# A change to a kernel

A Trainium2 kernel in Tile for eight cores. Each change is traced through the code before it is run; then its result is given, and at the end why.

## The inputs

From the reference program:

~~~python
kernel_name = 'mk_flamingo_gated_d1_seqx_r2_437b8b'
~~~

The reference program's inputs, by name, type and shape, before any split over the cores:

~~~text
x: bfloat16 [8, 1024, 512]
ctx_768: bfloat16 [8, 1024, 384]
g_xattn: bfloat16 [1]
g_ffn: bfloat16 [1]
L0_xattn_Wq: bfloat16 [512, 512]
L0_xattn_Wk: bfloat16 [384, 512]
L0_xattn_Wv: bfloat16 [384, 512]
L0_xattn_Wo: bfloat16 [512, 512]
L0_xattn_bo: bfloat16 [512]
L0_ffn_Wq: bfloat16 [512, 512]
L0_ffn_bq: bfloat16 [512]
L0_ffn_Wk: bfloat16 [512, 512]
L0_ffn_bk: bfloat16 [512]
L0_ffn_Wv: bfloat16 [512, 512]
L0_ffn_bv: bfloat16 [512]
L0_ffn_Wp: bfloat16 [512, 512]
L0_ffn_bp: bfloat16 [512]
L0_ffn_Wr: bfloat16 [15, 512]
L0_ffn_br: bfloat16 [15]
L0_ffn_Ws: bfloat16 [2, 512]
L0_ffn_bs: bfloat16 [2]
L0_ffn_temperature: bfloat16 [16, 1, 1]
L0_ffn_query_embedding: bfloat16 [16, 1, 32]
~~~

## The kernel

This version passes the check below. Parts that the changes do not touch are left out, as marked.

~~~python
from concourse import bass, mybir
from concourse.masks import make_identity
BF = mybir.dt.bfloat16
F32 = mybir.dt.float32
I32 = mybir.dt.int32
AF = mybir.ActivationFunctionType
ALU = mybir.AluOpType
AX = mybir.AxisListType
GROUPS = [list(range(8))]
LN_EPS = 1e-5
F_SHIFT = -28.0
R_LO = 1e-30
R_HI = 1e25
def input_shard_spec():
    allc = ("core_a", "core_b", "hbm")
    return {"x": (allc, None, None), "ctx_768": (allc, None, None)}
def exact_path(tc, ins, out):
    nc = tc.nc
    V, S, T, G, SP = nc.vector, nc.scalar, nc.tensor, nc.gpsimd, nc.sync
    gd = nc.dram_tensor("gath_exact", [8, 128, 4096], BF)
    def bcast(ap, p=128):
        return ap.unsqueeze(0).to_broadcast([p] + list(ap.shape))
    with tc.sbuf_pool(name="ec", bufs=1) as ec, tc.sbuf_pool(name="ew", bufs=2) as ew, \
            tc.psum_pool(name="es", bufs=2) as es, tc.psum_pool(name="et", bufs=1) as et, \
            tc.psum_pool(name="em", bufs=2) as em:
        def load(nm, shape, src, tag=None):
            t = ec.tile(shape, BF, name=nm, tag=tag or nm)
            SP.dma_start(out=t[:], in_=src)
            return t
        def load_w(nm, a):
            return load("e_" + nm, [128, a, 512], ins[nm][:, :].rearrange("(a p) o -> p a o", p=128), tag=f"wl{a}")
        def load_b(nm, ap, n):
            return load("e_" + nm, [128, n], bcast(ap))
        x_sb = load("e_x", [128, 8, 512], ins["x"][0].rearrange("(t p) d -> p t d", p=128))
        c_sb = load("e_c", [128, 8, 384], ins["ctx_768"][0].rearrange("(t p) d -> p t d", p=128))
        ident = ec.tile([128, 128], BF, name="e_id")
        make_identity(nc, ident[:])
        nhalf = ec.tile([128, 16], F32, name="e_nh")
        V.memset(nhalf[:], -0.5)
        g2 = ec.tile([128, 2], BF, name="e_g2")
        SP.dma_start(out=g2[:, 0:1], in_=bcast(ins["g_xattn"][:]))
        SP.dma_start(out=g2[:, 1:2], in_=bcast(ins["g_ffn"][:]))
        tg = ec.tile([128, 2], F32, name="e_tg")
# ... lines 44 to 48 left out
        sp = ec.tile([128, 16], F32, name="e_sp")
# ... lines 50 to 54 left out
        def tpose(dst, srcs, p=128):
            pt = et.tile([128, 8, 128], BF, name="e_tp")
            for i, s in enumerate(srcs):
                T.transpose(pt[:, i, 0:p], s, ident[0:p, 0:p])
            V.tensor_copy(dst, pt[:, 0:len(srcs), 0:p])
        def rows_T(dst, src, n):
            for t in range(8):
                tpose(dst[:, :, t * 128:(t + 1) * 128], [src[:, t, i * 128:(i + 1) * 128] for i in range(n)])
        def norm_T(dst, src):
            for t in range(8):
                st = ew.tile([128, 6], F32, name="e_st")
                mv = ew.tile([128, 2], F32, name="e_mv")
                V.bn_stats(st[:], src[:, t, :])
                V.bn_aggr(mv[:], st[:])
                rs = ew.tile([128, 1], F32, name="e_rs")
                G.tensor_scalar(rs[:], mv[:, 1:2], 1.0, LN_EPS, op0=ALU.mult, op1=ALU.add)
                G.tensor_tensor(rs[:], rs[:], nhalf[:, 0:1], op=ALU.pow)
                xn = ew.tile([128, 512], BF, name="e_xn")
                V.tensor_scalar(xn[:], src[:, t, :], mv[:, 0:1], rs[:], op0=ALU.subtract, op1=ALU.mult)
                tpose(dst[:, :, t * 128:(t + 1) * 128], [xn[:, i * 128:(i + 1) * 128] for i in range(4)])
        def cols(dst, w, n, src):
            for ct in range(4):
                for c in range(2):
                    p = em.tile([128, 512], F32, name="e_pj")
                    for i in range(n):
                        T.matmul(p[:], w[:, i, ct * 128:(ct + 1) * 128], src[:, i, c * 512:(c + 1) * 512],
                                 start=i == 0, stop=i == n - 1)
                    V.tensor_copy(dst[:, ct, c * 512:(c + 1) * 512], p[:])
        def rows(src, w, n, evac):
            for t in range(8):
                p = em.tile([128, 512], F32, name="e_pj")
                for i in range(n):
                    T.matmul(p[:], src[:, i, t * 128:(t + 1) * 128], w[:, i, :], start=i == 0, stop=i == n - 1)
                evac(t, p)
        def attend(dst, qT, kT, v, nh, hd, scale):
            for t in range(8):
                for h in range(nh):
                    r0, ct = (h * hd) % 128, (h * hd) // 128
                    s = es.tile([128, 1024], F32, name="e_s")
# ... lines 94 to 96 left out
                    nb = ew.tile([128, 1], F32, name="e_nb")
                    V.tensor_reduce(nb[:], s[:], axis=AX.X, op=ALU.max)
                    V.tensor_scalar(nb[:], nb[:], -scale, None, op0=ALU.mult)
                    p = ew.tile([128, 1024], BF, name="e_p")
                    sm = ew.tile([128, 1], F32, name="e_sm")
                    S.activation(p[:], s[:], AF.Exp, bias=nb[:], scale=scale, accum_out=sm[:])
                    V.reciprocal(sm[:], sm[:])
                    pT = ew.tile([128, 8, 128], BF, name="e_pT")
                    tpose(pT[:], [p[:, k * 128:(k + 1) * 128] for k in range(8)])
                    o = em.tile([128, 512], F32, name="e_pj")
# ... lines 107 to 109 left out
        cT = ec.tile([128, 3, 1024], BF, name="e_cT")
        xT = ec.tile([128, 4, 1024], BF, name="e_xT")
        qT = ec.tile([128, 4, 1024], BF, name="e_qT")
        kT = ec.tile([128, 4, 1024], BF, name="e_kT")
        v = ec.tile([128, 8, 512], BF, name="e_v")
        o = ec.tile([128, 8, 512], BF, name="e_o")
        x2 = ec.tile([128, 8, 512], F32, name="e_x2")
# ... lines 117 to 124 left out
        def add_x(t, p):
            V.tensor_tensor(x2[:, t, :], p[:], bo[:], op=ALU.add)
            V.scalar_tensor_tensor(x2[:, t, :], x2[:, t, :], tg[:, 0:1], x_sb[:, t, :], op0=ALU.mult, op1=ALU.add)
        rows(xT, load_w("L0_xattn_Wo", 4), 4, add_x)
        norm_T(xT, x2)
        def load_wT(nm):
            w = load_w(nm, 4)
            wT = ec.tile([128, 4, 512], BF, name="e_wT", tag="wT")
            for it in range(4):
                tpose(wT[:, it, :].rearrange("p (a o) -> p a o", a=4), [w[:, a, it * 128:(it + 1) * 128] for a in range(4)])
            return wT
        bias = {n: load_b(f"L0_ffn_{n}", ins[f"L0_ffn_{n}"][:], 512) for n in ("bq", "bk", "bv", "bp")}
        qe = load_b("L0_ffn_query_embedding", ins["L0_ffn_query_embedding"][:, 0, :].flatten(), 512)
        def heads(ap):
            return ap.rearrange("p (h d) -> p h d", d=32)
        def q_row(t, p):
            q = ew.tile([128, 512], F32, name="e_q")
            V.tensor_tensor(q[:], p[:], bias["bq"][:], op=ALU.add)
            sq = ew.tile([128, 512], F32, name="e_sq")
            V.tensor_tensor(sq[:], q[:], q[:], op=ALU.mult)
            n = ew.tile([128, 16], F32, name="e_n")
            V.tensor_reduce(n[:], heads(sq[:]), axis=AX.X, op=ALU.add)
            G.tensor_tensor(n[:], n[:], nhalf[:], op=ALU.pow)
            V.tensor_tensor(heads(q[:]), heads(q[:]), n[:].unsqueeze(2).to_broadcast([128, 16, 32]), op=ALU.mult)
            V.tensor_tensor(o[:, t, :], q[:], qe[:], op=ALU.add)
        rows(xT, load_wT("L0_ffn_Wq"), 4, q_row)
        rows_T(qT, o, 4)
        def k_row(t, p):
            q = ew.tile([128, 512], F32, name="e_q")
            V.tensor_tensor(q[:], p[:], bias["bk"][:], op=ALU.add)
            V.tensor_tensor(heads(o[:, t, :]), heads(q[:]), sp[:].unsqueeze(2).to_broadcast([128, 16, 32]), op=ALU.mult)
# ... lines 156 to 160 left out
        wrs = ec.tile([17, 512], BF, name="e_wrs")
        SP.dma_start(out=wrs[0:15, :], in_=ins["L0_ffn_Wr"][:, :])
        SP.dma_start(out=wrs[15:17, :], in_=ins["L0_ffn_Ws"][:, :])
        brs = ec.tile([128, 17], BF, name="e_brs")
        SP.dma_start(out=brs[:, 0:15], in_=bcast(ins["L0_ffn_br"][:]))
        SP.dma_start(out=brs[:, 15:17], in_=bcast(ins["L0_ffn_bs"][:]))
        wrsT = ec.tile([128, 4, 17], BF, name="e_wrsT")
        tpose(wrsT[:], [wrs[:, i * 128:(i + 1) * 128] for i in range(4)], 17)
        g = ec.tile([128, 8], F32, name="e_g")
        def gate(t, p):
            l = ew.tile([128, 17], F32, name="e_l")
            V.tensor_tensor(l[:], p[:, 0:17], brs[:], op=ALU.add)
            m8 = ew.tile([128, 8], F32, name="e_m8")
            V.max(m8[:], l[:, 0:15])
            m2 = ew.tile([128, 1], F32, name="e_m2")
            V.tensor_reduce(m2[:], l[:, 15:17], axis=AX.X, op=ALU.max)
            e = ew.tile([128, 20], F32, name="e_e")
# ... lines 178 to 181 left out
            sm = ew.tile([128, 3], F32, name="e_s3")
# ... lines 183 to 186 left out
            sw = ew.tile([128, 2], F32, name="e_sw")
            V.tensor_scalar(sw[:], e[:, 18:20], sm[:, 1:2], None, op0=ALU.mult)
            a = ew.tile([128, 2], F32, name="e_a")
            V.tensor_tensor(a[:, 0:1], sm[:, 2:3], sm[:, 0:1], op=ALU.mult)
            V.scalar_tensor_tensor(a[:, 0:1], a[:, 0:1], 3.0, sw[:, 1:2], op0=ALU.mult, op1=ALU.mult)
            V.tensor_reduce(a[:, 1:2], sw[:], axis=AX.X, op=ALU.add)
            V.scalar_tensor_tensor(a[:, 0:1], a[:, 1:2], sw[:, 0:1], a[:, 0:1], op0=ALU.mult, op1=ALU.add)
            V.tensor_scalar(g[:, t:t + 1], a[:, 0:1], 2.0, None, op0=ALU.mult)
        for t in range(8):
            p = em.tile([128, 512], F32, name="e_pj")
# ... lines 197 to 199 left out
        def fin(t, p):
            q = ew.tile([128, 512], F32, name="e_q")
            V.scalar_tensor_tensor(q[:], p[:], g[:, t:t + 1], bias["bp"][:], op0=ALU.mult, op1=ALU.add)
            V.scalar_tensor_tensor(o[:, t, :], q[:], tg[:, 1:2], x2[:, t, :], op0=ALU.mult, op1=ALU.add)
        rows(xT, load_wT("L0_ffn_Wp"), 4, fin)
        with tc.collective(replica_groups=GROUPS, shared_outs=[gd[:, :, :]], sems=1) as cc:
# ... lines 206 to 212 left out
def kernel(tc, ins, outs):
    nc = tc.nc
    out = outs[0]
    with tc.sbuf_pool(name="fl", bufs=1) as fl:
        bad = main_path(tc, ins, out, fl)
    with tc.If(bad != 0):
        exact_path(tc, ins, out)
def main_path(tc, ins, out, fl):
    nc = tc.nc
    V, S, T, G, SP = nc.vector, nc.scalar, nc.tensor, nc.gpsimd, nc.sync
    x_d = ins["x"][0]
    c_d = ins["ctx_768"][0]
    from contextlib import ExitStack
    with ExitStack() as es:
        cst = es.enter_context(tc.sbuf_pool(name="cst", bufs=1))
        wk = es.enter_context(tc.sbuf_pool(name="wk", bufs=2))
        pp = es.enter_context(tc.sbuf_pool(name="pp", bufs=10))
        ps = es.enter_context(tc.psum_pool(name="ps", bufs=1))
        ring = {"s": [0, 2], "ax": [6, 4], "af": [4], "mm": [7, 5]}
        turn = {"s": 0, "ax": 0, "af": 0, "mm": 0}
        def bank(kind, shape, dt):
            r = ring[kind]
            b = r[turn[kind] % len(r)]
            turn[kind] += 1
            n = "x".join(str(v) for v in shape[1:]) + ("b" if dt == BF else "")
            nm = f"{kind}{b}_{n}"
            return ps.tile(shape, dt, name=nm, tag=nm, offset=b * 2048)
        x_sb = cst.tile([128, 8, 512], BF, name="x_sb", tag="G0")
        x2 = cst.tile([128, 8, 512], F32, name="x2")
        c_sb = cst.tile([128, 8, 384], BF, name="c_sb", tag="A")
        cT = cst.tile([128, 3, 1024], BF, name="cT", tag="Y")
        xnT = cst.tile([128, 4, 1024], BF, name="xnT", tag="G1")
        wq = cst.tile([128, 4, 512], BF, name="wq", tag="B")
        wkk = cst.tile([128, 3, 512], BF, name="wkk")
        wv = cst.tile([128, 3, 512], BF, name="wv")
        wo = cst.tile([128, 4, 512], BF, name="wo")
        qT = cst.tile([128, 4, 1024], BF, name="qT", tag="G2")
        kT = cst.tile([128, 4, 1024], BF, name="kT", tag="G3")
        vx = cst.tile([128, 8, 8, 66], BF, name="vx")
        fkT = cst.tile([128, 4, 1024], BF, name="fkT")
        vf = cst.tile([128, 8, 16, 34], BF, name="vf")
        wT = [cst.tile([128, 4, 512], BF, name=f"wT{i}") for i in range(4)]
        wrsT = cst.tile([128, 4, 17], BF, name="wrsT")
        wrs = cst.tile([17, 512], BF, name="wrs")
        ident = cst.tile([128, 128], BF, name="ident")
        ones = cst.tile([128, 128], BF, name="ones")
        bo_b = cst.tile([128, 512], BF, name="bo_b")
        bq_b = cst.tile([128, 512], BF, name="bq_b")
        bv_b = cst.tile([128, 512], BF, name="bv_b")
        bp_b = cst.tile([128, 512], BF, name="bp_b")
        qe_b = cst.tile([128, 512], BF, name="qe_b")
        brs_b = cst.tile([128, 17], BF, name="brs_b")
        bk_c = cst.tile([128, 4], BF, name="bk_c")
        bk_f = cst.tile([128, 4], F32, name="bk_f")
        tm_r = cst.tile([128, 16], BF, name="tm_r")
        spk = cst.tile([128, 4], F32, name="spk")
        sp1 = cst.tile([128, 16], F32, name="sp1")
        bps = cst.tile([128, 512], F32, name="bps")
        bos = cst.tile([128, 512], F32, name="bos")
        g2 = cst.tile([128, 2], BF, name="g2")
        tg = cst.tile([128, 2], F32, name="tg")
        nhalf = cst.tile([128, 4], F32, name="nhalf")
        rr = cst.tile([128, 192], F32, name="rr")
        rx = rr[:, 0:64].rearrange("p (c a q h) -> p c a q h", c=4, a=4, q=2)
        rf = rr[:, 64:192].rearrange("p (c a q h) -> p c a q h", c=4, a=4, q=2)
        def bcast(ap, p=128):
            return ap.unsqueeze(0).to_broadcast([p] + list(ap.shape))
        SP.dma_start(out=x_sb[:, 0, :], in_=x_d[0:128, :])
        S.dma_start(out=x_sb[:, 1, :], in_=x_d[128:256, :])
        SP.dma_start(out=tm_r[:], in_=bcast(ins["L0_ffn_temperature"][:, 0, 0]))
        S.dma_start(out=c_sb[:, 0:2, :], in_=c_d[0:256, :].rearrange("(t p) c -> p t c", p=128))
        SP.dma_start(out=g2[:, 0:1], in_=bcast(ins["g_xattn"][:]))
        SP.dma_start(out=g2[:, 1:2], in_=bcast(ins["g_ffn"][:]))
        SP.dma_start(out=c_sb[:, 2:4, :], in_=c_d[256:512, :].rearrange("(t p) c -> p t c", p=128))
        S.dma_start(out=wkk[:], in_=ins["L0_xattn_Wk"][:, :].rearrange("(a p) o -> p a o", p=128))
        SP.dma_start(out=wq[:], in_=ins["L0_xattn_Wq"][:, :].rearrange("(a p) o -> p a o", p=128))
        SP.dma_start(out=c_sb[:, 4:8, :], in_=c_d[512:1024, :].rearrange("(t p) c -> p t c", p=128))
        SP.dma_start(out=wv[:], in_=ins["L0_xattn_Wv"][:, :].rearrange("(a p) o -> p a o", p=128))
        SP.dma_start(out=x_sb[:, 2:4, :], in_=x_d[256:512, :].rearrange("(t p) c -> p t c", p=128))
        wraw = []
        def load_raw(nm):
            w = wk.tile([128, 4, 512], BF, name="wraw", bufs=2)
            SP.dma_start(out=w[:], in_=ins[nm][:, :].rearrange("(a p) i -> p a i", p=128))
            wraw.append(w)
        load_raw("L0_ffn_Wk")
        load_raw("L0_ffn_Wq")
        SP.dma_start(out=wo[:], in_=ins["L0_xattn_Wo"][:, :].rearrange("(a p) o -> p a o", p=128))
        SP.dma_start(out=bo_b[:], in_=bcast(ins["L0_xattn_bo"][:]))
        with nc.allow_non_contiguous_dma(reason="tiny per-partition parameters"):
            SP.dma_start(out=bk_c[:], in_=ins["L0_ffn_bk"][:].rearrange("(t p) -> p t", p=128))
        SP.dma_start(out=bp_b[:], in_=bcast(ins["L0_ffn_bp"][:]))
        SP.dma_start(out=x_sb[:, 4:8, :], in_=x_d[512:1024, :].rearrange("(t p) c -> p t c", p=128))
        SP.dma_start(out=bq_b[:], in_=bcast(ins["L0_ffn_bq"][:]))
        SP.dma_start(out=qe_b[:], in_=bcast(ins["L0_ffn_query_embedding"][:, 0, :].flatten()))
        SP.dma_start(out=bv_b[:], in_=bcast(ins["L0_ffn_bv"][:]))
        SP.dma_start(out=wrs[0:15, :], in_=ins["L0_ffn_Wr"][:, :])
        SP.dma_start(out=wrs[15:17, :], in_=ins["L0_ffn_Ws"][:, :])
        SP.dma_start(out=brs_b[:, 0:15], in_=bcast(ins["L0_ffn_br"][:]))
        SP.dma_start(out=brs_b[:, 15:17], in_=bcast(ins["L0_ffn_bs"][:]))
        load_raw("L0_ffn_Wv")
        load_raw("L0_ffn_Wp")
        make_identity(nc, ident[:])
        V.memset(nhalf[:], -0.5)
        V.memset(ones[:], 1.0)
        G.memset(vx[:, :, :, 64:65], 1.0)
        G.memset(vf[:, :, :, 32:33], 1.0)
        def transpose4(dst, srcs, eng=None):
            n = len(srcs)
            p = bank("mm", [128, 4, 128], BF)
            for i, s in enumerate(srcs):
                T.transpose(p[:, i, :], s, ident[:])
            if eng is S:
                S.copy(dst, p[:, 0:n, :])
            else:
                V.tensor_copy(dst, p[:, 0:n, :])
        xn = {}
        def ln_a(src, c, key):
            mv = wk.tile([128, 2, 2], F32, name="mv", bufs=3)
            rs = wk.tile([128, 2], F32, name="rs", bufs=3)
            for i in range(2):
                st = wk.tile([128, 6], F32, name="st", bufs=4)
                V.bn_stats(st[:], src[:, 2 * c + i, :])
                V.bn_aggr(mv[:, i, :], st[:])
            G.tensor_scalar(rs[:], mv[:, :, 1], 1.0, LN_EPS, op0=ALU.mult, op1=ALU.add)
            G.tensor_tensor(rs[:], rs[:], nhalf[:, 0:2], op=ALU.pow)
            xn[(key, c)] = (mv, rs)
        def ln_b(src, c, key):
            mv, rs = xn.pop((key, c))
            for i in range(2):
                v = wk.tile([128, 512], BF, name="xn", bufs=4)
                V.tensor_scalar(v[:], src[:, 2 * c + i, :], mv[:, i, 0:1], rs[:, i:i + 1], op0=ALU.subtract, op1=ALU.mult)
                xn[(key, c, i)] = v
        def ln_c(dst, c, i, key):
            v = xn.pop((key, c, i))
            t = 2 * c + i
            transpose4(dst[:, :, t * 128:(t + 1) * 128], [v[:, k * 128:(k + 1) * 128] for k in range(4)])
        def x_lna(c):
            ln_a(x_sb, c, "x")
        def x_lnb(c):
            ln_b(x_sb, c, "x")
        def x_lnc(c):
            for i in range(2):
                ln_c(xnT, c, i, "x")
        def x_res(t):
            G.tensor_tensor(x2[:, t, :], x_sb[:, t, :], bos[:], op=ALU.add)
        def ctx_tile(t, eng=None):
            transpose4(cT[:, :, t * 128:(t + 1) * 128], [c_sb[:, t, i * 128:(i + 1) * 128] for i in range(3)], eng)
        def x_q(ct0, n, c, eng=None):
            p = bank("mm", [128, 2, 256], F32)
            for j in range(n):
                ct = ct0 + j
                for i in range(4):
                    T.matmul(p[:, j, :], wq[:, i, ct * 128:(ct + 1) * 128], xnT[:, i, c * 256:(c + 1) * 256],
                             start=i == 0, stop=i == 3, skip_group_check=True)
            (S.copy if eng is S else V.tensor_copy)(qT[:, ct0:ct0 + n, c * 256:(c + 1) * 256], p[:, 0:n, :])
        def x_k(ct, c, eng=None):
            p = bank("mm", [128, 512], F32)
            for i in range(3):
                T.matmul(p[:], wkk[:, i, ct * 128:(ct + 1) * 128], cT[:, i, c * 512:(c + 1) * 512],
                         start=i == 0, stop=i == 2)
            (S.copy if eng is S else V.tensor_copy)(kT[:, ct, c * 512:(c + 1) * 512], p[:])
        def x_v(t, eng=None):
            p = bank("mm", [128, 512], F32)
            for i in range(3):
                T.matmul(p[:], cT[:, i, t * 128:(t + 1) * 128], wv[:, i, :], start=i == 0, stop=i == 2)
            (S.copy if eng is S else V.tensor_copy)(vx[:, t, :, 0:64], p[:].rearrange("p (h d) -> p h d", d=64))
        def w_transpose(wi, it):
            transpose4(wT[wi][:, it, :].rearrange("p (a o) -> p a o", a=4),
                       [wraw[(0, 2, 1, 3)[wi]][:, ot, it * 128:(it + 1) * 128] for ot in range(4)])
        def wrs_transpose():
            p = bank("mm", [128, 4, 18], BF)
            for i in range(4):
                T.transpose(p[:, i, 0:17], wrs[:, i * 128:(i + 1) * 128], ident[0:17, 0:17])
            V.tensor_copy(wrsT[:], p[:, :, 0:17])
        P = {}
        acc = {}
        osb = {}
        late = {}
        def x_s(c, pr, kp):
            s = bank("s", [128, 2, 2, 256], F32)
            for k in range(2):
                for j in range(2):
                    kt = 2 * kp + k
                    T.matmul(s[:, j, k, :], kT[64 * j:64 * j + 64, pr, kt * 128:(kt + 1) * 128],
                             qT[64 * j:64 * j + 64, pr, c * 256:(c + 1) * 256],
                             start=True, stop=True, skip_group_check=True)
            p = pp.tile([128, 2, 2, 256], BF, name="p")
            S.activation(p[:], s[:], AF.Exp, scale=64 ** -0.5)
            P[("x", c, pr, kp)] = p
        def x_av(c, pr, kp):
            p = P.pop(("x", c, pr, kp))
            if kp == 0:
                acc["x"] = bank("ax", [128, 2, 2, 65], F32)
                if pr == 0:
                    osb[("x", c)] = wk.tile([128, 2, 512], BF, name="osx")
# ... lines 408 to 419 left out
        def f_s(c, Q, kp, us):
            ss = {u: bank("s", [128, 2, 2, 256], F32) for u in us}
            for k in range(2):
                for u in us:
                    for h in range(2):
                        j, kt = 2 * u + h, 2 * kp + k
                        T.matmul(ss[u][:, h, k, :], fkT[32 * j:32 * j + 32, Q, kt * 128:(kt + 1) * 128],
                                 late["fqT"][32 * j:32 * j + 32, Q, c * 256:(c + 1) * 256],
                                 start=True, stop=True, skip_group_check=True, tile_position=(32 * j, 0))
            for u in us:
                p = pp.tile([128, 2, 2, 256], BF, name="p")
                S.activation(p[:], ss[u][:], AF.Exp, bias=F_SHIFT)
                P[("f", c, Q, kp, u)] = p
        def f_av(c, Q, kp, u):
            split = c < 2
            p = P.pop(("f", c, Q, kp, u))
            first, last = split or kp == 0, split or kp == 3
            if first and u == 0:
                acc["f"] = bank("af", [128, 2, 4, 33], F32)
                if Q == 0 and kp == 0:
                    osb[("f", c)] = wk.tile([128, 2, 512], BF, name="osf")
                    if c == 0:
                        late["part"] = cst.tile([128, 2, 4, 264], F32, name="part", tag="B")
# ... lines 443 to 450 left out
            if last and u == 1:
                src = a[:]
                if split:
                    pv = late["part"][:, c, Q].rearrange("p (q h d) -> p q h d", q=2, h=4)
                    if kp == 0:
                        V.tensor_copy(pv, a[:])
                    else:
                        V.tensor_tensor(pv, pv, a[:], op=ALU.add)
                    src = pv
                if kp == 3:
                    r = rf[:, c, Q]
                    V.reciprocal(r, src[:, :, :, 32])
                    V.tensor_tensor(osb[("f", c)][:, :, Q * 128:(Q + 1) * 128].rearrange("p q (h d) -> p q h d", d=32),
                                    src[:, :, :, 0:32], r.unsqueeze(3).to_broadcast([128, 2, 4, 32]), op=ALU.mult)
        oT = {}
        def xp1(t):
            o = osb[("x", t // 2)]
            oT[t] = wk.tile([128, 4, 128], BF, name="oT", bufs=3)
            transpose4(oT[t][:], [o[:, t % 2, i * 128:(i + 1) * 128] for i in range(4)])
        def xp2(t):
            p = bank("mm", [128, 512], F32)
            o = oT.pop(t)
            for i in range(4):
                T.matmul(p[:], o[:, i, :], wo[:, i, :], start=i == 0, stop=i == 3)
            V.scalar_tensor_tensor(x2[:, t, :], p[:], tg[:, 0:1], x2[:, t, :], op0=ALU.mult, op1=ALU.add)
        def y_lna(c):
            ln_a(x2, c, "y")
        def y_lnb(c):
            ln_b(x2, c, "y")
        def xp3(t):
            if t == 0:
                late["ynT"] = cst.tile([128, 4, 1024], BF, name="ynT", tag="Y")
            ln_c(late["ynT"], t // 2, t % 2, "y")
        def x_bp(t):
            G.tensor_tensor(x2[:, t, :], x2[:, t, :], bps[:], op=ALU.add)
        def f_k(cp, c):
            p = bank("mm", [128, 2, 256], F32)
            for j in range(2):
                ct = 2 * cp + j
                for i in range(4):
                    T.matmul(p[:, j, :], wT[0][:, i, ct * 128:(ct + 1) * 128], late["ynT"][:, i, c * 256:(c + 1) * 256],
                             start=i == 0, stop=i == 3, skip_group_check=True)
            for j in range(2):
                ct = 2 * cp + j
                V.tensor_scalar(fkT[:, ct, c * 256:(c + 1) * 256], p[:, j, :], bk_f[:, ct:ct + 1], spk[:, ct:ct + 1],
                                op0=ALU.add, op1=ALU.mult)
        def f_v(t):
            p = bank("mm", [128, 512], F32)
            for i in range(4):
                T.matmul(p[:], late["ynT"][:, i, t * 128:(t + 1) * 128], wT[1][:, i, :], start=i == 0, stop=i == 3)
            V.tensor_tensor(vf[:, t, :, 0:32], p[:].rearrange("p (h d) -> p h d", d=32),
                            bv_b[:].rearrange("p (h d) -> p h d", d=32), op=ALU.add)
        qrow = {}
        def f_q1(t):
            c, i = t // 2, t % 2
            if i == 0:
                qrow[c] = [wk.tile([128, 2, 512], F32, name="qr", bufs=1), wk.tile([128, 32], F32, name="qs")]
            qr, qs = qrow[c]
            p = bank("mm", [128, 512], F32)
            for k in range(4):
                T.matmul(p[:], late["ynT"][:, k, t * 128:(t + 1) * 128], wT[2][:, k, :], start=k == 0, stop=k == 3)
            V.tensor_tensor(qr[:, i, :], p[:], bq_b[:], op=ALU.add)
            sq = wk.tile([128, 512], F32, name="sq", bufs=3)
            G.tensor_tensor(sq[:], qr[:, i, :], qr[:, i, :], op=ALU.mult)
            qrow[(c, i, "sq")] = sq
        def f_q1b(t):
            c, i = t // 2, t % 2
            qs, sq = qrow[c][1], qrow.pop((c, i, "sq"))
            V.tensor_reduce(qs[:, i * 16:(i + 1) * 16], sq[:].rearrange("p (h d) -> p h d", d=32), axis=AX.X, op=ALU.add)
        def f_q2(c):
            qr, a = qrow[c]
            y = wk.tile([128, 32], F32, name="qy")
            u = wk.tile([128, 32], F32, name="qu")
            h = wk.tile([128, 32], F32, name="qh")
            V.tensor_scalar(u[:].bitcast(I32), a[:].bitcast(I32), 1, None, op0=ALU.logical_shift_right)
            V.tensor_scalar(y[:].bitcast(I32), u[:].bitcast(I32), -1.0, float(0x5F3759DF), op0=ALU.mult, op1=ALU.add)
            V.tensor_scalar(h[:], a[:], -0.5, None, op0=ALU.mult)
            for _ in range(3):
                V.tensor_tensor(u[:], y[:], y[:], op=ALU.mult)
                V.tensor_tensor(u[:], u[:], h[:], op=ALU.mult)
                V.scalar_tensor_tensor(y[:], u[:], 1.5, y[:], op0=ALU.add, op1=ALU.mult)
            for i in range(2):
                m = wk.tile([128, 512], F32, name="sq", bufs=3)
                G.tensor_tensor(m[:].rearrange("p (h d) -> p h d", d=32), qr[:, i, :].rearrange("p (h d) -> p h d", d=32),
                                y[:, i * 16:(i + 1) * 16].unsqueeze(2).to_broadcast([128, 16, 32]), op=ALU.mult)
                qb = wk.tile([128, 512], BF, name="qb", bufs=4)
                G.tensor_tensor(qb[:], m[:], qe_b[:], op=ALU.add)
                qrow[(c, i)] = qb
        def f_q3(t):
            qb = qrow.pop((t // 2, t % 2))
            if t == 0:
                late["fqT"] = cst.tile([128, 4, 1024], BF, name="fqT", tag="A")
            transpose4(late["fqT"][:, :, t * 128:(t + 1) * 128], [qb[:, k * 128:(k + 1) * 128] for k in range(4)])
        hT = {}
        def fp0(c, Q):
            if Q == 0:
                hT[c] = wk.tile([128, 2, 4, 128], BF, name="hT")
            p = bank("mm", [128, 4, 128], BF)
            for i in range(2):
                T.transpose(p[:, i, :], osb[("f", c)][:, i, Q * 128:(Q + 1) * 128], ident[:])
            V.tensor_copy(hT[c][:, :, Q, :], p[:, 0:2, :])
        gt = {}
        def fp1(c):
# ... lines 554 to 559 left out
            ls = wk.tile([128, n, 17], F32, name="ls")
            V.tensor_tensor(ls[:], lg[:], brs_b[:].unsqueeze(1).to_broadcast([128, n, 17]), op=ALU.add)
            e = wk.tile([128, n, 20], F32, name="e")
            m8 = wk.tile([128, n, 8], F32, name="m8")
            m2 = wk.tile([128, n], F32, name="m2")
# ... lines 565 to 570 left out
            gt[c] = e
        def fp1e(c):
            S.activation(gt[c][:], gt[c][:], AF.Exp)
        def fp2(c):
            n = 2
            e = gt[c]
            sm = wk.tile([128, n, 3], F32, name="sm")
# ... lines 578 to 580 left out
            rc = wk.tile([128, n, 2], F32, name="rc")
            V.reciprocal(rc[:], sm[:, :, 0:2])
            sw = wk.tile([128, n, 2], F32, name="sw")
            V.tensor_tensor(sw[:], e[:, :, 18:20], rc[:, :, 1:2].to_broadcast([128, n, 2]), op=ALU.mult)
            g = wk.tile([128, n], F32, name="g")
            gs = wk.tile([128, n], F32, name="gs")
# ... lines 587 to 593 left out
            gt[("res", c)] = wk.tile([128, 2, 512], BF, name="res")
        def fp3(c, i):
            p = bank("mm", [128, 512], F32)
            for k in range(4):
                T.matmul(p[:], hT[c][:, i, k, :], wT[3][:, k, :], start=k == 0, stop=k == 3)
            V.scalar_tensor_tensor(gt[("res", c)][:, i, :], p[:], gt[c][:, i:i + 1], x2[:, 2 * c + i, :],
                                   op0=ALU.mult, op1=ALU.add)
        def send(c, i):
            t = 2 * c + i
            gd = cst.tile([128, 8, 512], BF, name=f"gd{t}", tag=f"G{t % 4}")
            with tc.collective(replica_groups=GROUPS, shared_outs=[gd[:]], sems=1) as cc:
                (recv,) = cc.sems
                inc = cc.remote_dma_broadcast_einops(gd[:], gt[("res", c)][:, i, :], remote_sem=recv,
                                                     repeat="R p f -> S p R f")
                cc.wait_inc(recv, inc, acquire=[gd[:]])
            SP.dma_start(out=out[:, t * 128:(t + 1) * 128, :].rearrange("r p d -> p r d"), in_=gd[:])
        cnt = fl.tile([128, 3], F32, name="cnt")
        cntb = fl.tile([128, 1], BF, name="cntb")
        okm = fl.tile([128, 192], F32, name="okm")
        flag = fl.tile([128, 1], I32, name="flag")
        flags = fl.tile([128, 8, 1], I32, name="flags")
        fsum = fl.tile([128, 1], I32, name="fsum")
        def in_range(lo, hi, k):
            V.tensor_scalar(okm[:, lo:hi], rr[:, lo:hi], R_LO, None, op0=ALU.is_ge)
            V.scalar_tensor_tensor(okm[:, lo:hi], rr[:, lo:hi], R_HI, okm[:, lo:hi], op0=ALU.is_le, op1=ALU.mult)
            V.tensor_reduce(cnt[:, k:k + 1], okm[:, lo:hi], axis=AX.X, op=ALU.add)
        def share_flag():
            V.tensor_tensor(cntb[:], cnt[:, 0:1], cnt[:, 1:2], op=ALU.add)
            p = bank("mm", [128, 1], F32)
            T.matmul(p[:], ones[:], cntb[:], start=True, stop=True)
            V.tensor_scalar(flag[:], p[:], float(128 * 192) - 0.5, None, op0=ALU.is_lt)
            with tc.collective(replica_groups=GROUPS, shared_outs=[flags[:]], sems=1) as cc:
                (recv,) = cc.sems
                inc = cc.remote_dma_broadcast_einops(flags[:], flag[:], remote_sem=recv, repeat="R p f -> S p R f")
                cc.wait_inc(recv, inc, acquire=[flags[:]])
            V.tensor_reduce(fsum[:], flags[:, :, 0], axis=AX.X, op=ALU.max)
        def params():
            V.scalar_tensor_tensor(sp1[:], tm_r[:], -1.0, tm_r[:], op0=ALU.mult, op1=ALU.min)
            S.activation(sp1[:], sp1[:], AF.Exp)
            S.activation(sp1[:], sp1[:], AF.Ln, bias=1.0)
            S.activation(tg[:], g2[:], AF.Exp, scale=2.0)
        def params2():
            V.scalar_tensor_tensor(sp1[:], tm_r[:], 0.0, sp1[:], op0=ALU.max, op1=ALU.add)
            for g in range(4):
                V.tensor_scalar(spk[32 * g:32 * g + 32, :],
                                sp1[32 * g:32 * g + 32, :].rearrange("p (t g) -> p t g", g=4)[:, :, g],
                                32.0 ** -0.5, None, op0=ALU.mult)
            V.tensor_copy(bk_f[:], bk_c[:])
            V.tensor_scalar(tg[:], tg[:], 1.0, None, op0=ALU.add)
            V.reciprocal(tg[:], tg[:])
            V.tensor_scalar(tg[:], tg[:], -2.0, 1.0, op0=ALU.mult, op1=ALU.add)
        def scaled_biases():
            V.tensor_scalar(bos[:], bo_b[:], tg[:, 0:1], None, op0=ALU.mult)
            V.tensor_scalar(bps[:], bp_b[:], tg[:, 1:2], None, op0=ALU.mult)
        xs = [(c, pr, kp) for c in range(4) for pr in range(4) for kp in range(4)]
        fu = [(c, Q, kp, u) for c, kps in ((0, (0,)), (0, (1,)), (1, (0,)), (1, (1,)))
              for kp in kps for Q in range(4) for u in range(2)]
        units = [("x",) + v for v in xs[:32]]
        for i in range(32):
            units.append(("x",) + xs[32 + i])
            units.append(("f",) + fu[i])
        quads = [(c, Q, kp) for kp in (2, 3) for c in range(2) for Q in range(4)]
        quads += [(c, Q, kp) for c in range(2, 4) for Q in range(4) for kp in range(4)]
        bgx, bgf = {}, {}
        def at(i, *tasks):
            bgx.setdefault(i, []).extend(tasks)
        def af(i, *tasks):
            bgf.setdefault(i, []).extend(tasks)
        at(0, (ctx_tile, 4, S), (ctx_tile, 5, S), (x_q, 1, 1, 0), (ctx_tile, 6, S), (ctx_tile, 7, S), (x_k, 0, 1, S))
        at(1, (x_k, 1, 0, S), (x_v, 0))
        at(2, (x_v, 1), (x_v, 2, S), (x_q, 2, 2, 0))
        at(3, (x_k, 1, 1, S), (x_v, 3))
        at(4, (x_v, 4), (x_k, 2, 0, S))
        at(5, (x_v, 5, S), (x_v, 6), (params2,))
        at(6, (x_k, 2, 1, S), (x_v, 7), (x_lna, 1))
        at(7, (x_lnb, 1), (x_k, 3, 0, S), (scaled_biases,))
        at(8, (x_lnc, 1), (x_res, 0), (x_res, 1))
        at(9, (x_k, 3, 1, S))
        at(10, (x_q, 0, 2, 1))
        at(12, (x_q, 2, 2, 1))
        for it in range(4):
            at(11 + it, (w_transpose, 0, it))
            at(14 + it, (w_transpose, 2, it))
            at(26 + it, (w_transpose, 1, it))
            af(9 + it, (w_transpose, 3, it))
        af(13, (wrs_transpose,))
        at(14, (x_res, 2)); at(16, (x_res, 3)); at(32, (x_res, 4)); at(34, (x_res, 5)); at(52, (x_res, 6)); at(54, (x_res, 7))
        at(22, (x_lna, 2)); at(24, (x_lnb, 2)); at(25, (x_lnc, 2)); at(27, (x_q, 0, 2, 2)); at(29, (x_q, 2, 2, 2))
        at(23, (x_lna, 3)); at(26, (x_lnb, 3)); at(28, (x_lnc, 3)); at(30, (x_q, 0, 2, 3)); at(32, (x_q, 2, 2, 3))
        for c, b, add in ((0, 18, at), (1, 34, at), (2, 65, at), (3, 0, af)):
            h = 1 if add is at else 0
            add(b, (xp1, 2 * c), (xp1, 2 * c + 1))
            add(b + 1, (xp2, 2 * c))
            add(b + 1 + h, (xp2, 2 * c + 1), (y_lna, c))
            add(b + 2 + 2 * h, (y_lnb, c))
            add(b + 3 + 2 * h, (xp3, 2 * c), (xp3, 2 * c + 1))
            add(b + 4 + 3 * h, (f_k, 0, c))
            add(b + 4 + 4 * h, (f_k, 1, c))
            add(b + 6 + 5 * h, (x_bp, 2 * c))
            add(b + 7 + 5 * h, (x_bp, 2 * c + 1))
        def q_tasks(add, b, c, g):
            add(b, (f_q1, 2 * c))
            add(b + g, (f_q1, 2 * c + 1))
            add(b + 2 * g, (f_q1b, 2 * c))
            add(b + 3 * g, (f_q1b, 2 * c + 1), (f_q2, c))
            add(b + 6 * g, (f_q3, 2 * c), (f_q3, 2 * c + 1))
        q_tasks(at, 24, 0, 1)
        q_tasks(at, 54, 1, 1)
        q_tasks(af, 5, 2, 1)
        q_tasks(af, 18, 3, 1)
        at(31, (f_v, 0)); at(32, (f_v, 1)); at(45, (f_v, 2)); at(47, (f_v, 3))
        at(78, (f_v, 4)); at(80, (f_v, 5)); af(5, (f_v, 6)); af(6, (f_v, 7))
        def post_tasks(b, c):
            af(b, (fp1, c)); af(b + 1, (fp1e, c)); af(b + 2, (fp2, c))
            af(b + 3, (fp3, c, 0)); af(b + 4, (fp3, c, 1), (send, c, 0)); af(b + 5, (send, c, 1))
        post_tasks(15, 0)
        post_tasks(22, 1)
        post_tasks(35, 2)
        af(40, (in_range, 0, 160, 0))
        EP = mybir.EngineType
        with tc.manual_schedule(engines={EP.PE, EP.Activation, EP.DVE, EP.Pool}):
            x_lna(0)
            params()
            ctx_tile(0, S)
            ctx_tile(1, S)
            x_lnb(0)
            ctx_tile(2, S)
            ctx_tile(3, S)
            x_lnc(0)
            x_k(0, 0, S)
            x_q(0, 1, 0)
            def score(n):
                un = units[n]
                if un[0] == "x":
                    x_s(*un[1:])
                else:
                    f_s(un[1], un[2], un[3], (un[4],))
            pend = []
            def do_av():
                un = pend.pop(0)
                (x_av if un[0] == "x" else f_av)(*un[1:])
            score(0)
            for i, un in enumerate(units):
                if i == 32:
                    ring["ax"] = [6]
                if i + 1 < len(units):
                    score(i + 1)
                pend.append(un)
                if len(pend) > 1 and i >= 6:
                    do_av()
                if len(pend) > 1 and i >= 9:
                    do_av()
                for fn, *a in bgx.get(i, []):
                    fn(*a)
            while pend:
                do_av()
            ring.update(s=[0, 2, 4], af=[6], mm=[7])
            f_s(*quads[0], (0, 1))
            for i, st in enumerate(quads):
                if i + 1 < len(quads):
                    f_s(*quads[i + 1], (0, 1))
                pend += [("f",) + st + (u,) for u in range(2)]
                if len(pend) > 2:
                    do_av()
                    do_av()
                    pc, pQ, pk = quads[i - 1]
                    if pk == 3:
                        bgf.setdefault(i + 1, []).insert(0, (fp0, pc, pQ))
                for fn, *a in bgf.get(i, []):
                    fn(*a)
            ring.update(mm=[7, 0, 1, 2, 3])
            while pend:
                do_av()
            fp0(3, 3)
            fp1(3)
            in_range(160, 192, 1)
            share_flag()
            fp1e(3)
            fp2(3)
            for i in range(2):
                fp3(3, i)
                send(3, i)
        bad = nc.values_load(fsum[0:1, 0:1], min_val=0, max_val=1)
    return bad
~~~

## The check

Each version is built for the chip and then run in the instruction-level simulator with its race detector on. The run must end, and the outputs must be finite and agree with the reference within bounds. A version can fail by a data race, a semaphore race, a deadlock, NaN or inf, wrong values, a read of memory that it has not written, or a refusal by the build. The simulator fills memory that was never written with NaN and refuses most reads of bytes that still belong to an earlier tile. Tile gives a tile its slot at its first write; tiles of one tag take their slots in the order in which the code first writes them, while other ready work may be reordered; a deadlock over slots is found when the kernel is built. The race detector takes semaphore waits and drains, with what follows from them, as order. Queue order serves between TensorE's matmuls and transposes, except in the row-tile case below; on another engine it does not order a compute instruction's write after an earlier compute instruction's read, whatever the distance. It also counts as data races, when nothing orders them, two engines on one PSUM bank and 32-partition quadrant, reads included; two matmuls from different row tiles of one tiling mode into one bank and quadrant; and two Pool instructions in which different Q7 cores both read or both write the same 16 partitions, the cores being counted from each operand's start partition. A wait on an engine's compute instruction covers its earlier compute instructions. Most reads of SBUF or PSUM bytes last written under another tensor's name are refused, padding included.

## Change 1, to the kernel above

~~~diff
--- before.py
+++ after.py
@@ -289,6 +289,7 @@
         SP.dma_start(out=c_sb[:, 4:8, :], in_=c_d[512:1024, :].rearrange("(t p) c -> p t c", p=128))
         SP.dma_start(out=wv[:], in_=ins["L0_xattn_Wv"][:, :].rearrange("(a p) o -> p a o", p=128))
         SP.dma_start(out=x_sb[:, 2:4, :], in_=x_d[256:512, :].rearrange("(t p) c -> p t c", p=128))
+        SP.dma_start(out=x_sb[:, 4:8, :], in_=x_d[512:1024, :].rearrange("(t p) c -> p t c", p=128))
         wraw = []
         def load_raw(nm):
             w = wk.tile([128, 4, 512], BF, name="wraw", bufs=2)
@@ -301,7 +302,6 @@
         with nc.allow_non_contiguous_dma(reason="tiny per-partition parameters"):
             SP.dma_start(out=bk_c[:], in_=ins["L0_ffn_bk"][:].rearrange("(t p) -> p t", p=128))
         SP.dma_start(out=bp_b[:], in_=bcast(ins["L0_ffn_bp"][:]))
-        SP.dma_start(out=x_sb[:, 4:8, :], in_=x_d[512:1024, :].rearrange("(t p) c -> p t c", p=128))
         SP.dma_start(out=bq_b[:], in_=bcast(ins["L0_ffn_bq"][:]))
         SP.dma_start(out=qe_b[:], in_=bcast(ins["L0_ffn_query_embedding"][:, 0, :].flatten()))
         SP.dma_start(out=bv_b[:], in_=bcast(ins["L0_ffn_bv"][:]))
@@ -326,33 +326,33 @@
             else:
                 V.tensor_copy(dst, p[:, 0:n, :])
         xn = {}
-        def ln_a(src, c, key):
-            mv = wk.tile([128, 2, 2], F32, name="mv", bufs=3)
-            rs = wk.tile([128, 2], F32, name="rs", bufs=3)
-            for i in range(2):
-                st = wk.tile([128, 6], F32, name="st", bufs=4)
-                V.bn_stats(st[:], src[:, 2 * c + i, :])
-                V.bn_aggr(mv[:, i, :], st[:])
-            G.tensor_scalar(rs[:], mv[:, :, 1], 1.0, LN_EPS, op0=ALU.mult, op1=ALU.add)
-            G.tensor_tensor(rs[:], rs[:], nhalf[:, 0:2], op=ALU.pow)
-            xn[(key, c)] = (mv, rs)
+        def ln_a(src, c, i, key):
+            if i == 0:
+                xn[(key, c)] = (wk.tile([128, 2, 2], F32, name="mv", bufs=4), wk.tile([128, 2], F32, name="rs", bufs=4))
+            mv, rs = xn[(key, c)]
+            st = wk.tile([128, 6], F32, name="st", bufs=4)
+            V.bn_stats(st[:], src[:, 2 * c + i, :])
+            V.bn_aggr(mv[:, i, :], st[:])
+            if i == 1:
+                G.tensor_scalar(rs[:], mv[:, :, 1], 1.0, LN_EPS, op0=ALU.mult, op1=ALU.add)
+                G.tensor_tensor(rs[:], rs[:], nhalf[:, 0:2], op=ALU.pow)
         def ln_b(src, c, key):
             mv, rs = xn.pop((key, c))
             for i in range(2):
                 v = wk.tile([128, 512], BF, name="xn", bufs=4)
                 V.tensor_scalar(v[:], src[:, 2 * c + i, :], mv[:, i, 0:1], rs[:, i:i + 1], op0=ALU.subtract, op1=ALU.mult)
                 xn[(key, c, i)] = v
-        def ln_c(dst, c, i, key):
+        def ln_c(dst, c, i, key, eng=None):
             v = xn.pop((key, c, i))
             t = 2 * c + i
-            transpose4(dst[:, :, t * 128:(t + 1) * 128], [v[:, k * 128:(k + 1) * 128] for k in range(4)])
+            transpose4(dst[:, :, t * 128:(t + 1) * 128], [v[:, k * 128:(k + 1) * 128] for k in range(4)], eng)
         def x_lna(c):
-            ln_a(x_sb, c, "x")
+            ln_a(x_sb, c, 0, "x")
+            ln_a(x_sb, c, 1, "x")
         def x_lnb(c):
             ln_b(x_sb, c, "x")
-        def x_lnc(c):
-            for i in range(2):
-                ln_c(xnT, c, i, "x")
+        def x_lnc(c, i, eng=None):
+            ln_c(xnT, c, i, "x", eng)
         def x_res(t):
             G.tensor_tensor(x2[:, t, :], x_sb[:, t, :], bos[:], op=ALU.add)
         def ctx_tile(t, eng=None):
@@ -376,9 +376,9 @@
             for i in range(3):
                 T.matmul(p[:], cT[:, i, t * 128:(t + 1) * 128], wv[:, i, :], start=i == 0, stop=i == 2)
             (S.copy if eng is S else V.tensor_copy)(vx[:, t, :, 0:64], p[:].rearrange("p (h d) -> p h d", d=64))
-        def w_transpose(wi, it):
+        def w_transpose(wi, it, eng=None):
             transpose4(wT[wi][:, it, :].rearrange("p (a o) -> p a o", a=4),
-                       [wraw[(0, 2, 1, 3)[wi]][:, ot, it * 128:(it + 1) * 128] for ot in range(4)])
+                       [wraw[(0, 2, 1, 3)[wi]][:, ot, it * 128:(it + 1) * 128] for ot in range(4)], eng)
         def wrs_transpose():
             p = bank("mm", [128, 4, 18], BF)
             for i in range(4):
@@ -463,24 +463,23 @@
                     V.tensor_tensor(osb[("f", c)][:, :, Q * 128:(Q + 1) * 128].rearrange("p q (h d) -> p q h d", d=32),
                                     src[:, :, :, 0:32], r.unsqueeze(3).to_broadcast([128, 2, 4, 32]), op=ALU.mult)
         oT = {}
-        def xp1(t):
+        def xp1(t, eng=None):
             o = osb[("x", t // 2)]
             oT[t] = wk.tile([128, 4, 128], BF, name="oT", bufs=3)
-            transpose4(oT[t][:], [o[:, t % 2, i * 128:(i + 1) * 128] for i in range(4)])
+            transpose4(oT[t][:], [o[:, t % 2, i * 128:(i + 1) * 128] for i in range(4)], eng)
         def xp2(t):
             p = bank("mm", [128, 512], F32)
             o = oT.pop(t)
             for i in range(4):
                 T.matmul(p[:], o[:, i, :], wo[:, i, :], start=i == 0, stop=i == 3)
             V.scalar_tensor_tensor(x2[:, t, :], p[:], tg[:, 0:1], x2[:, t, :], op0=ALU.mult, op1=ALU.add)
-        def y_lna(c):
-            ln_a(x2, c, "y")
+            ln_a(x2, t // 2, t % 2, "y")
         def y_lnb(c):
             ln_b(x2, c, "y")
-        def xp3(t):
+        def xp3(t, eng=None):
             if t == 0:
                 late["ynT"] = cst.tile([128, 4, 1024], BF, name="ynT", tag="Y")
-            ln_c(late["ynT"], t // 2, t % 2, "y")
+            ln_c(late["ynT"], t // 2, t % 2, "y", eng)
         def x_bp(t):
             G.tensor_tensor(x2[:, t, :], x2[:, t, :], bps[:], op=ALU.add)
         def f_k(cp, c):
@@ -536,11 +535,11 @@
                 qb = wk.tile([128, 512], BF, name="qb", bufs=4)
                 G.tensor_tensor(qb[:], m[:], qe_b[:], op=ALU.add)
                 qrow[(c, i)] = qb
-        def f_q3(t):
+        def f_q3(t, eng=None):
             qb = qrow.pop((t // 2, t % 2))
             if t == 0:
                 late["fqT"] = cst.tile([128, 4, 1024], BF, name="fqT", tag="A")
-            transpose4(late["fqT"][:, :, t * 128:(t + 1) * 128], [qb[:, k * 128:(k + 1) * 128] for k in range(4)])
+            transpose4(late["fqT"][:, :, t * 128:(t + 1) * 128], [qb[:, k * 128:(k + 1) * 128] for k in range(4)], eng)
         hT = {}
         def fp0(c, Q):
             if Q == 0:
@@ -648,10 +647,12 @@
         xs = [(c, pr, kp) for c in range(4) for pr in range(4) for kp in range(4)]
         fu = [(c, Q, kp, u) for c, kps in ((0, (0,)), (0, (1,)), (1, (0,)), (1, (1,)))
               for kp in kps for Q in range(4) for u in range(2)]
-        units = [("x",) + v for v in xs[:32]]
-        for i in range(32):
-            units.append(("x",) + xs[32 + i])
-            units.append(("f",) + fu[i])
+        units = [("x",) + v for v in xs[:36]]
+        left = [("x",) + v for v in xs[36:]]
+        for v in fu:
+            units.append(("f",) + v)
+            if left:
+                units.append(left.pop(0))
         quads = [(c, Q, kp) for kp in (2, 3) for c in range(2) for Q in range(4)]
         quads += [(c, Q, kp) for c in range(2, 4) for Q in range(4) for kp in range(4)]
         bgx, bgf = {}, {}
@@ -661,54 +662,52 @@
             bgf.setdefault(i, []).extend(tasks)
         at(0, (ctx_tile, 4, S), (ctx_tile, 5, S), (x_q, 1, 1, 0), (ctx_tile, 6, S), (ctx_tile, 7, S), (x_k, 0, 1, S))
         at(1, (x_k, 1, 0, S), (x_v, 0))
-        at(2, (x_v, 1), (x_v, 2, S), (x_q, 2, 2, 0))
+        at(2, (x_v, 1), (x_v, 2, S), (x_q, 2, 2, 0), (x_lna, 1))
         at(3, (x_k, 1, 1, S), (x_v, 3))
-        at(4, (x_v, 4), (x_k, 2, 0, S))
-        at(5, (x_v, 5, S), (x_v, 6), (params2,))
-        at(6, (x_k, 2, 1, S), (x_v, 7), (x_lna, 1))
-        at(7, (x_lnb, 1), (x_k, 3, 0, S), (scaled_biases,))
-        at(8, (x_lnc, 1), (x_res, 0), (x_res, 1))
-        at(9, (x_k, 3, 1, S))
-        at(10, (x_q, 0, 2, 1))
-        at(12, (x_q, 2, 2, 1))
+        at(4, (x_v, 4), (x_k, 2, 0, S), (x_lnb, 1), (x_lna, 2))
+        at(5, (x_v, 5, S), (x_v, 6))
+        at(6, (x_k, 2, 1, S), (x_v, 7), (params2,))
+        at(7, (x_k, 3, 0, S), (scaled_biases,), (x_lnc, 1, 0, S))
+        at(8, (x_lnc, 1, 1, S), (x_lnb, 2), (x_res, 0))
+        at(9, (x_k, 3, 1, S), (x_lna, 3))
+        at(10, (x_q, 0, 2, 1), (x_lnc, 2, 0, S), (x_res, 1))
+        at(11, (x_lnc, 2, 1, S), (x_lnb, 3))
+        at(12, (x_q, 2, 2, 1), (x_res, 2))
+        at(13, (x_lnc, 3, 0, S)); at(14, (x_lnc, 3, 1, S), (x_res, 3))
+        at(16, (x_res, 4)); at(17, (x_res, 5)); at(19, (x_res, 6)); at(20, (x_res, 7))
         for it in range(4):
-            at(11 + it, (w_transpose, 0, it))
-            at(14 + it, (w_transpose, 2, it))
-            at(26 + it, (w_transpose, 1, it))
-            af(9 + it, (w_transpose, 3, it))
-        af(13, (wrs_transpose,))
-        at(14, (x_res, 2)); at(16, (x_res, 3)); at(32, (x_res, 4)); at(34, (x_res, 5)); at(52, (x_res, 6)); at(54, (x_res, 7))
-        at(22, (x_lna, 2)); at(24, (x_lnb, 2)); at(25, (x_lnc, 2)); at(27, (x_q, 0, 2, 2)); at(29, (x_q, 2, 2, 2))
-        at(23, (x_lna, 3)); at(26, (x_lnb, 3)); at(28, (x_lnc, 3)); at(30, (x_q, 0, 2, 3)); at(32, (x_q, 2, 2, 3))
-        for c, b, add in ((0, 18, at), (1, 34, at), (2, 65, at), (3, 0, af)):
-            h = 1 if add is at else 0
-            add(b, (xp1, 2 * c), (xp1, 2 * c + 1))
-            add(b + 1, (xp2, 2 * c))
-            add(b + 1 + h, (xp2, 2 * c + 1), (y_lna, c))
-            add(b + 2 + 2 * h, (y_lnb, c))
-            add(b + 3 + 2 * h, (xp3, 2 * c), (xp3, 2 * c + 1))
-            add(b + 4 + 3 * h, (f_k, 0, c))
-            add(b + 4 + 4 * h, (f_k, 1, c))
-            add(b + 6 + 5 * h, (x_bp, 2 * c))
-            add(b + 7 + 5 * h, (x_bp, 2 * c + 1))
-        def q_tasks(add, b, c, g):
-            add(b, (f_q1, 2 * c))
-            add(b + g, (f_q1, 2 * c + 1))
-            add(b + 2 * g, (f_q1b, 2 * c))
-            add(b + 3 * g, (f_q1b, 2 * c + 1), (f_q2, c))
-            add(b + 6 * g, (f_q3, 2 * c), (f_q3, 2 * c + 1))
-        q_tasks(at, 24, 0, 1)
-        q_tasks(at, 54, 1, 1)
-        q_tasks(af, 5, 2, 1)
-        q_tasks(af, 18, 3, 1)
-        at(31, (f_v, 0)); at(32, (f_v, 1)); at(45, (f_v, 2)); at(47, (f_v, 3))
-        at(78, (f_v, 4)); at(80, (f_v, 5)); af(5, (f_v, 6)); af(6, (f_v, 7))
-        def post_tasks(b, c):
-            af(b, (fp1, c)); af(b + 1, (fp1e, c)); af(b + 2, (fp2, c))
-            af(b + 3, (fp3, c, 0)); af(b + 4, (fp3, c, 1), (send, c, 0)); af(b + 5, (send, c, 1))
-        post_tasks(15, 0)
-        post_tasks(22, 1)
-        post_tasks(35, 2)
+            at(15 + it // 2, (w_transpose, 0, it, S))
+            at(21 + it // 2, (w_transpose, 2, it, S))
+            at(28 + it, (w_transpose, 1, it, S))
+            at(68 + 2 * it, (w_transpose, 3, it, S))
+        at(78, (wrs_transpose,))
+        at(24, (x_q, 0, 2, 2)); at(31, (x_q, 2, 2, 2))
+        at(33, (x_q, 0, 2, 3)); at(35, (x_q, 2, 2, 3))
+        def post_x(add, c, b):
+            for n, task in zip(b, ((xp1, 2 * c, S), (xp1, 2 * c + 1, S), (xp2, 2 * c), (xp2, 2 * c + 1), (y_lnb, c),
+                                   (xp3, 2 * c, S), (xp3, 2 * c + 1, S), (f_k, 0, c), (f_k, 1, c),
+                                   (x_bp, 2 * c), (x_bp, 2 * c + 1))):
+                add(n, task)
+        def q_tasks(add, c, b):
+            for n, task in zip(b, ((f_q1, 2 * c), (f_q1, 2 * c + 1), (f_q1b, 2 * c), (f_q1b, 2 * c + 1), (f_q2, c),
+                                   (f_q3, 2 * c), (f_q3, 2 * c + 1))):
+                add(n, task)
+        post_x(at, 0, (18, 18, 19, 20, 22, 23, 24, 26, 27, 36, 37))
+        q_tasks(at, 0, (25, 26, 27, 28, 28, 33, 34))
+        post_x(at, 1, (35, 35, 36, 37, 39, 41, 42, 44, 45, 58, 60))
+        q_tasks(at, 1, (46, 48, 49, 50, 51, 57, 58))
+        post_x(at, 2, (63, 63, 64, 65, 67, 69, 71, 73, 75, 90, 92))
+        post_x(af, 3, (0, 0, 1, 1, 2, 3, 3, 4, 5, 20, 21))
+        q_tasks(af, 2, (8, 9, 9, 10, 10, 14, 15))
+        q_tasks(af, 3, (21, 22, 22, 23, 23, 29, 30))
+        at(32, (f_v, 0)); at(34, (f_v, 1)); at(47, (f_v, 2)); at(49, (f_v, 3))
+        at(80, (f_v, 4)); at(84, (f_v, 5)); af(6, (f_v, 6)); af(7, (f_v, 7))
+        def post_f(c, b):
+            for n, task in zip(b, ((fp1, c), (fp1e, c), (fp2, c), (fp3, c, 0), (fp3, c, 1), (send, c, 0), (send, c, 1))):
+                af(n, task)
+        post_f(0, (16, 17, 17, 18, 19, 19, 20))
+        post_f(1, (20, 21, 21, 24, 25, 25, 26))
+        post_f(2, (35, 36, 36, 37, 38, 38, 39))
         af(40, (in_range, 0, 160, 0))
         EP = mybir.EngineType
         with tc.manual_schedule(engines={EP.PE, EP.Activation, EP.DVE, EP.Pool}):
@@ -719,7 +718,8 @@
             x_lnb(0)
             ctx_tile(2, S)
             ctx_tile(3, S)
-            x_lnc(0)
+            x_lnc(0, 0)
+            x_lnc(0, 1)
             x_k(0, 0, S)
             x_q(0, 1, 0)
             def score(n):
@@ -753,13 +753,16 @@
                 if i + 1 < len(quads):
                     f_s(*quads[i + 1], (0, 1))
                 pend += [("f",) + st + (u,) for u in range(2)]
+                tasks = bgf.get(i, [])
+                for fn, *a in tasks[:1]:
+                    fn(*a)
                 if len(pend) > 2:
                     do_av()
                     do_av()
                     pc, pQ, pk = quads[i - 1]
                     if pk == 3:
                         bgf.setdefault(i + 1, []).insert(0, (fp0, pc, pQ))
-                for fn, *a in bgf.get(i, []):
+                for fn, *a in tasks[1:]:
                     fn(*a)
             ring.update(mm=[7, 0, 1, 2, 3])
             while pend:
~~~

### Trace

**Step 1. Hunks.**
- The `x_sb[:, 4:8, :]` load moves ahead of the `wraw` loads on the SP queue.
- `ln_a` takes one row tile `i`. `mv` and `rs` get 4 buffers, and `y_lna` is folded into `xp2`.
- `ln_c`, `x_lnc`, `w_transpose`, `xp1`, `xp3` and `f_q3` gain `eng`, which picks ScalarE or VectorE for evacuating the `mm` bank.
- `units` becomes 36 x units, then alternating f and x, then trailing f units.
- All `at`/`af` slots are rewritten, touching tags A, B, Y, G0 to G3 and `wraw`.
- The prologue calls `x_lnc(0, 0)` and `x_lnc(0, 1)`.
- In the quads loop, the first background task of a trip runs before the two `do_av` calls and the rest run after.

**Step 2. The moved load.** `x_lna(2)` now runs at unit 4 and reads `x_sb[:, 4:6]`. Does the load precede everything that can block SP? `wraw` has 2 slots, so the third `load_raw` (Wv) waits for `w_transpose(0, …)` at units 15 and 16. The x load now stands ahead of even the first `load_raw`. No cycle arises. Wp waits for wi=2 at 21 and 22. Wv is read from 28 and Wp from 68.

**Step 3. `ln_a` split.** `i == 0` creates the pair, `i == 1` closes it on Pool, and `ln_b` pops it.
- x: lna at 2, 4, 9; lnb at 4, 8, 11.
- y0: `xp2(0)` at 19, `xp2(1)` at 20, lnb at 22.
- At most two pairs are live out of four buffers.
- `xn` has 4 buffers and each `ln_b` takes 2. x1 is consumed at 7 and 8, with `(x_lnc, 1, 1, S)` listed before `(x_lnb, 2)` at 8. x2 is consumed at 10 and 11, before `(x_lnb, 3)` in the list at 11.

Every slot is released by an earlier instruction in the list.

**Step 4. ScalarE evacuation.** `S.copy(dst, p[:, 0:n, :])` reads bf16 PSUM and writes SBUF, which the Trainium skill's PSUM page allows for ScalarE at an element-aligned address. Destinations such as `dst[:, :, t*128:…]` match the VectorE form in shape. Legal.

**Step 5. Unit order.** f[k] sits at index 36+2k for k ≤ 27. x[36+k] sits at 37+2k, so x63 is at 91. f28 to f31 sit at 92 to 95, for a total of 96. Lag is one unit from i=13 on.
- x c=0 ends at unit 15, its av is at 16, and `xp1` is at 18.
- c=1 ends at 31, av at 32, `xp1` at 35.
- c=2 ends at x47 = index 59, av at 60, `xp1` at 63.
- c=3 av is at 92, `xp1` in quad trip 0.

All ordered. `x_av` is partly left out, so its evacuation is not judged.

**Step 6. Query columns for x units.** `x_q(0,2,1)` at 10 follows `x_lnc(1, …)` at 7 and 8. Chunk 1 is scored first at i=15. Chunk 2 is written at 24, scored at i=31. `x_q(2,2,2)` at 31 precedes x40 (index 45). Chunk 3 is written at 33 and 35, and x48 is at 61. The last read of `wq` is at 35. Does `part`, also tag B, come later? Its first `f_av` is at i=37. Closed by `at(33, (x_q, 0, 2, 3)); at(35, (x_q, 2, 2, 3))`.

**Step 7. Interleaved f units.**
- f0 (index 36) is scored at i=35, needing `fqT` columns 0:256. `f_q3(0)` and `f_q3(1)` are at 33 and 34. `fkT` columns 0:256 come from `f_k` at 26 and 27. `vf` 0 and 1 come at 32 and 34, with the av at 37.
- f8 (index 52) is scored at 51, needing `fkT` columns 256:512, written at 44 and 45. `vf` 2 and 3 are at 47 and 49.
- f16 (index 68) is scored at 67, needing `fqT` 256:512, written at 57 and 58.

Tag A: `fqT` replaces `c_sb`, last read by `ctx_tile(7)` at unit 0. Tag Y: `cT` is last read by `x_k(3,1)` at 9, and `ynT` is first written at 23. Ordered throughout.

**Step 8. Quads.** `quads` starts with 2·2·4 = 16 entries (kp 2 and 3, chunks 0 and 1). So quads[16] = (2, 0, 0) and quads[32] = (3, 0, 0).
- Trip 0 scores quads[1], kp=2. `fkT` 512:768 was written at units 73 and 75.
- Trip 7 scores quads[8], kp=3. `f_k(…, 3)` is at trips 4 and 5.
- Trip 31 scores quads[32], chunk 3. `f_q3(6)` and `f_q3(7)` are at trips 29 and 30.

Is chunk 2 of `fqT` equally in time for trip 15? The slots are `q_tasks(af, 2, (8, 9, 9, 10, 10, 14, 15))`. By the zip, `f_q3(4)` is at trip 14 and `f_q3(5)` at trip 15.

The body of a trip begins with `f_s(*quads[i + 1], (0, 1))`, and only then come `tasks[:1]`, the avs and `tasks[1:]`. At i=15 that call is f_s(2, 0, 0). It reads `late["fqT"][32 * j:32 * j + 32, Q, c * 256:(c + 1) * 256]`, which is columns 512:768 of Q=0.
- Columns 512:640 come from `f_q3(4)` in trip 14.
- Columns 640:768 come from `f_q3(5)`, whose `transpose4` destination is `fqT[:, :, 640:768]`. It is traced after this read.

**Step 9. Could something rescue that read?** Dependencies follow code order, so the later write is made to wait for the read, not the reverse. PE is under `tc.manual_schedule`, where order is the written one. No other line writes `fqT`. Before the change the slot was 5+6 = 11, so this is new.

The bytes in question are 1280 to 1535 of each partition's tag-A slot. `c_sb` spanned 8·384·2 = 6144 bytes there, so they were last written under the earlier tile's name. The matmul's moving operand is therefore stale context data under a different tensor.

**Step 10. Remaining places.**
- fp0 for chunk 0 runs at trips 10 to 13, chunk 1 at 14 to 17, chunk 2 at 21, 25, 29 and 33. `fp1` runs at 16, 20 and 35.
- `vf` 6 and 7 at trips 6 and 7 precede the kp=3 avs from trip 9.
- `in_range(0,160)` at trip 40 follows chunk 2's last av at 32.
- `fp1`, `fp2` and `f_av` are partly left out and are not guessed at.

**Step 11. Weighing.** One fault stands, and it is certain on every schedule. The score matmul of quads[16] reads `fqT[:, 0, 640:768]` before `f_q3(5)` writes it, from bytes still belonging to `c_sb`. No build refusal or deadlock was found ahead of it. The forecast is a refused read of another tile's data, met before any wrong value could reach an output.

Verdict before the run: it reads memory that it has not written, or goes out of bounds (chance of passing: 3 in 100).

### Result

The version read memory that it had not written, or went out of bounds.

~~~text
concourse.bass_interp.WorkerFailure: Worker process crashed during simulation: 1 (exit code 1), 2 (exit code 1), 3 (exit code 1), 4 (exit code 1), 5 (exit code 1), 6 (exit code 1), 7 (exit code 1), 8 (exit code 1)
Worker 1 raised RuntimeError: Attempt to read data for sbuf tensor fqT_1248 (id: 137) accessed memory that's potentially conflicting with
- c_sb_111 (line 242, id: 8)
(The other workers' errors are in this exception's `raised`, and on stderr.)
~~~

## Trying a fix

Steps 8 and 9 already found this. The refused tensor fqT_1248 is the tag-A tile whose columns 640:768 f_q3(5) writes too late, and c_sb_111 from line 242 is the earlier tag-A tile there. f_q3(5) must be traced before trip 15 begins.

~~~diff
--- before.py
+++ after.py
@@ -699,5 +699,5 @@
         post_x(at, 2, (63, 63, 64, 65, 67, 69, 71, 73, 75, 90, 92))
         post_x(af, 3, (0, 0, 1, 1, 2, 3, 3, 4, 5, 20, 21))
-        q_tasks(af, 2, (8, 9, 9, 10, 10, 14, 15))
+        q_tasks(af, 2, (8, 9, 9, 10, 10, 14, 14))
         q_tasks(af, 3, (21, 22, 22, 23, 23, 29, 30))
         at(32, (f_v, 0)); at(34, (f_v, 1)); at(47, (f_v, 2)); at(49, (f_v, 3))
~~~

With both transposes in trip 14, f_s(2, 0, 0) in trip 15 depends on all of columns 512:768. Their qb tiles come from f_q2 in trip 10, so no wait turns back. Chunk 3 is ready at trip 30, before trip 31. No buffer is added; two uses of bank 7 follow each other in one trip, as they did before the change. A second fault hidden behind the refusal, perhaps in left-out lines, is the remaining risk. Chance of passing: 91 in 100.

The patched version passed the check.

The run confirms that `fqT` columns 512:768 are written before trip 15 scores them, and no second fault showed, in left-out lines included. The patched version was not run on a chip. The patch cures the order with one number. It gives up only the spacing of `f_q3(4)` and `f_q3(5)` over two trips. Chunk 3's slots, 29 and 30, already precede trip 31, so they need no mending.

## Why change 1 failed

The rule comes from the code and the message: for most reads, this matmul's included, a tile's bytes must be written under its own name before the read, and a trip's scores are issued ahead of that trip's own tasks. In the original kernel chunk 2 was protected by `f_q3` at 5+6 = 11, four trips before its first score.

A chip would be harmed too (not run): Tile makes the later write wait for the read, so the scores would use context data as queries. The range flag is not shown to catch that.

The trace in hindsight. Steps 8 and 9 hold and decided it. Step 1 overstates one thing: not all `at`/`af` slots are rewritten, since the lists of `at(0, …)`, `at(1, …)`, `at(3, …)` and `af(40, …)` stand unchanged in the diff. The finding does not rest on that. Recounted and agreeing: 96 units, x63 at index 91, `quads[16]` and `quads[32]`, bytes 1280 to 1535, `c_sb` at 6144 bytes, old slot 11. The first run reached the simulator, which settles the open build doubts: no slot deadlock and no refusal of the ScalarE evacuations. Step 5 left the evacuation in `x_av` unjudged, and step 10 left `fp1`, `fp2` and `f_av` unjudged. The patched version passed with all of them as they are.

To carry over. When task slots in a software-pipelined loop are moved, compare each producer's slot with the trip that prefetches its consumer: here scores for entry i+1 are issued at the top of trip i, so the producer must lie in trip i-1 or earlier.
